# A change to a kernel

A Trainium2 kernel in raw Bass. Each change is traced through the code before it is run; then its result is given, and at the end why.

## The inputs

From the reference program:

~~~python
kernel_name = 'mk_seq_preln_d2_jaxref_r8_9f8cfd'
~~~

The reference program's inputs, by name, type and shape:

~~~text
L0_attn_x: float32 [4, 512, 256]
L0_attn_q_kernel: float32 [16, 256, 128]
L0_attn_kv_kernel: float32 [2, 8, 256, 128]
L0_attn_out_kernel: float32 [16, 128, 256]
L0_attn_q_norm_scale: float32 [128]
L0_attn_k_norm_scale: float32 [128]
L0_ffn_gate_w: float32 [16, 256]
L0_ffn_w1: float32 [16, 352, 256]
L0_ffn_w2: float32 [16, 256, 176]
L0_ffn_shared_w1: float32 [704, 256]
L0_ffn_shared_w2: float32 [256, 352]
L1_attn_Wq: float32 [256, 256]
L1_attn_Wk: float32 [256, 256]
L1_attn_Wv: float32 [256, 256]
L1_attn_Wo: float32 [256, 256]
L1_attn_bo: float32 [256]
L1_ffn_w1: float32 [1024, 256]
L1_ffn_b1: float32 [1024]
L1_ffn_w2: float32 [256, 1024]
L1_ffn_b2: float32 [256]
~~~

## The kernel

This version passes the check below. Parts that the changes do not touch are left out, as marked.

~~~python
from contextlib import ExitStack
import concourse.bass as bass
from concourse import mybir
F32 = mybir.dt.float32
F32R = mybir.dt.float32r
BF16 = mybir.dt.bfloat16
ALU = mybir.AluOpType
ACT = mybir.ActivationFunctionType
AX = mybir.AxisListType
P = 128
BATCHES, SEQ, D = 4, 512, 256
TT = SEQ // P
KT = D // P
NTILES = BATCHES * TT
LN_EPS = 1e-5
HEADS0, KV0, HD0 = 16, 8, 128
RMS_EPS = 1e-6
ATTN_SCALE0 = 0.08838834764831845
GROUPS = KV0
STEPS = GROUPS * TT
RAW_RING, QK_RING = 10, 4
LAST_LAG = 8
EXPERTS, INTER, TOP_K, SHARED = 16, 176, 6, 352
FEATS = EXPERTS * INTER + SHARED
FT = -(-FEATS // P)
W1_PIECE = 5
PIECE = 32
HEADS1, HD1 = 16, 16
PAIRS = HEADS1 // 2
VW = 32
MAX_ROW = 48
SCALE1 = 0.25
DFF = 1024
HT = DFF // P
ROUTE = 22
NORMED = PAIRS // 2 + TT
QUANT_EPS = 1e-8
def build(nc, dram, out):
    with ExitStack() as ctx:
        def sem(name):
            return ctx.enter_context(nc.semaphore(name))
        def sb(name, shape, dt=F32, where=None):
            return (where or ctx).enter_context(nc.sbuf_tensor(name, shape, dt))
        ps = ctx.enter_context(nc.psum_tensor("ps", [P, 8, 512], F32))
        x_res = sb("x_res", [P, NTILES, D])
        xn = sb("xn", [P, TT, D])
        xnT = sb("xnT", [P, KT, SEQ])
        yT = sb("yT", [P, KT, SEQ])
        ident = sb("ident", [P, P])
        bn_st = sb("bn_st", [P, TT, 6])
        bn_mv = sb("bn_mv", [P, TT, 2])
        ln_ve = sb("ln_ve", [P, TT])
        ln_rs = sb("ln_rs", [P, TT])
# ... lines 54 to 107 left out
        wq1 = sb("wq1", [P, KT, PAIRS, P], where=part_c)
        wk1 = sb("wk1", [P, KT, PAIRS, P], where=part_c)
# ... lines 110 to 113 left out
        stack = sb("stack", [P, 4], where=part_c)
        v1 = sb("v1", [P, TT, HEADS1 * VW], where=part_c)
        qhi = sb("qhi", [P, 2, SEQ], F32R, part_c)
        khi = sb("khi", [P, 2, SEQ], F32R, part_c)
        qst = sb("qst", [P, 2, SEQ], F32R, part_c)
        kst = sb("kst", [P, 3, SEQ], F32R, part_c)
        qsm = sb("qsm", [P, 2, SEQ], F32R, part_c)
        nm1 = sb("nm1", [P, 2, TT, P], where=part_c)
        pT1 = sb("pT1", [P, 2, 4, TT, SEQ], where=part_c)
        oT1 = sb("oT1", [P, 2, SEQ], where=part_c)
        oinv = sb("oinv", [P, 2, TT, 4], where=part_c)
        otok = sb("otok", [P, TT, D], where=part_c)
# ... lines 126 to 155 left out
        ln_stats, ln_aggr, ln_var = sem("ln_stats"), sem("ln_aggr"), sem("ln_var")
        ln_rstd, xn_ready = sem("ln_rstd"), sem("xn_ready")
        xn_turned, xnT_ready = sem("xn_turned"), sem("xnT_ready")
        tables_scaled = sem("tables_scaled")
        projected, raw_kept, squared = sem("projected"), sem("raw_kept"), sem("squared")
# ... lines 161 to 167 left out
        out0_ready, out0_added = sem("out0_ready"), sem("out0_added")
# ... lines 169 to 171 left out
        gu_ready, silu_ready, gated_ready = sem("gu_ready"), sem("silu_ready"), sem("gated_ready")
        c_ready, act_ready, y_used = sem("c_ready"), sem("act_ready"), sem("y_used")
        yT_ready, y_turned, y_added = sem("yT_ready"), sem("y_turned"), sem("y_added")
        c_consts_ready = sem("c_consts_ready")
        v_ready, v_kept = sem("v_ready"), sem("v_kept")
        qk1_ready, qk1_hi, qk1_stacked = sem("qk1_ready"), sem("qk1_hi"), sem("qk1_stacked")
        s1_ready, s1_max = sem("s1_ready"), sem("s1_max")
        m_turned, qsm_ready = sem("m_turned"), sem("qsm_ready")
        st_ready, p1_ready = sem("st_ready"), sem("p1_ready")
        o1_ready, oT1_kept, o1_turned = sem("o1_ready"), sem("oT1_kept"), sem("o1_turned")
        o1_inv, o1_normed = sem("o1_inv"), sem("o1_normed")
        on_turned, oTn_ready, out1_ready, out1_added = (
            sem("on_turned"), sem("oTn_ready"), sem("out1_ready"), sem("out1_added"))
# ... lines 185 to 187 left out
        def wait(eng, s, value):
            if not (isinstance(value, int) and value <= 0):
                eng.wait_ge(s, value)
# ... lines 191 to 224 left out
        def _(pool):
            nc.gpsimd.memset(minus_half[:], -0.5).then_inc(half_set, 1)
            nc.gpsimd.memset(eps_sum[:], HD0 * RMS_EPS).then_inc(half_set, 1)
            pool.dma_start(ident_b[:], dram["c_ident"]).then_inc(masks_loaded, 16)
            pool.dma_start(window[:], dram["c_window"]).then_inc(masks_loaded, 16)
            pool.wait_ge(half_set, 2)
            def rstd(i):
                pool.wait_ge(ln_var, i + 1)
                nc.gpsimd.tensor_tensor(ln_rs[:], ln_ve[:], minus_half[:, 0:TT], ALU.pow).then_inc(ln_rstd, 1)
            with pool.Fori(0, BATCHES) as b:
                rstd(b)
                for n in range(STEPS):
                    k, s = b * STEPS + n, n % 2
                    pool.wait_ge(summed, k + 1)
                    if n >= 2:
                        pool.wait_ge(qk_normed, k - 1)
                    nc.gpsimd.tensor_tensor(msq[:, s, :], ssum[:, s, :], eps_sum[:], ALU.add).then_inc(meaned, 1)
                    pool.wait_ge(meaned, k + 1)
                    nc.gpsimd.tensor_tensor(rms[:, s, :], msq[:, s, :], minus_half[:, 0:3],
                                            ALU.pow).then_inc(rms_ready, 1)
                    pool.wait_ge(roped, k + 1)
                    nc.gpsimd.tensor_tensor(rot[:, s, :], rope1[:, s, :], rope2[:, s, :],
                                            ALU.add).then_inc(rotated, 1)
            pool.wait_ge(out0_added, BATCHES * TT)
            pool.dma_start(sel[:], dram["c_sel"]).then_inc(sel_loaded, 16)
            for part in range(1, 4):
                with pool.Fori(0, BATCHES) as b:
                    rstd(b + part * BATCHES)
        @block.vector
        def _(dve):
            V = nc.vector
            def layer_norm(i, b):
                for t in range(TT):
                    V.bn_stats(bn_st[:, t, :], x_res[:, bass.ds(b * TT + t, 1), :].rearrange("p a d -> p (a d)")
                               ).then_inc(ln_stats, 1)
                dve.wait_ge(ln_stats, i * TT + TT)
                V.memset(spare[:, 0:1], 0.0)
                for t in range(TT):
                    V.bn_aggr(bn_mv[:, t, :], bn_st[:, t, :]).then_inc(ln_aggr, 1)
                dve.wait_ge(ln_aggr, i * TT + TT)
                V.tensor_scalar(ln_ve[:], bn_mv[:, :, 1], LN_EPS, None, ALU.add).then_inc(ln_var, 1)
                dve.wait_ge(ln_rstd, i + 1)
                dve.wait_ge(xn_turned, i * KT + 1)
                for t in range(TT):
                    V.tensor_scalar(xn[:, t, :], x_res[:, bass.ds(b * TT + t, 1), :].rearrange("p a d -> p (a d)"),
                                    bn_mv[:, t, 0:1], ln_rs[:, t:t + 1],
                                    ALU.subtract, ALU.mult).then_inc(xn_ready, 1)
            def x_tile(b, t):
                return x_res[:, bass.ds(b * TT + t, 1), :].rearrange("p a d -> p (a d)")
# ... lines 274 to 280 left out
            for h in range(3):
                sc = qks[:, h:h + 1, :].to_broadcast((P, TT, P))
                lo, hi = sc[:, :, 0:H2], sc[:, :, H2:HD0]
                V.tensor_tensor(cos3[:, :, h, :], cos_in[:], sc, ALU.mult).then_inc(tables_scaled, 1)
                V.tensor_tensor(sin3[:, :, h, 0:H2], sin_in[:, :, 0:H2], hi, ALU.mult).then_inc(tables_scaled, 1)
                V.tensor_tensor(sin3[:, :, h, H2:HD0], sin_in[:, :, H2:HD0], lo, ALU.mult).then_inc(tables_scaled, 1)
            dve.wait_ge(tables_scaled, 11)
            dve.wait_ge(x_loaded, 16)
            with dve.Fori(0, BATCHES) as b:
                layer_norm(b, b)
                for n in range(STEPS + LAST_LAG):
                    k0 = b * STEPS
                    if 6 <= n < STEPS + 6:
                        m = n - 6
                        k, s, w = k0 + m, m % 2, (P if m % TT == 0 else 2 * P)
                        dve.wait_ge(prob_ready, k + 1)
                        V.reciprocal(rsums[:, s, :], psums[:, s, :]).then_inc(inv_ready, 1)
                        dve.wait_ge(inv_ready, k + 1)
                        if m >= 2:
# ... lines 300 to 349 left out
            def add_turned(i, b):
                for t in range(TT):
                    if t % 2 == 0:
                        dve.wait_ge(y_turned, i * 2 + t // 2 + 1)
                    V.tensor_tensor(x_tile(b, t), ps[:, 4 + t // 2, (t % 2) * D:(t % 2 + 1) * D], x_tile(b, t),
                                    ALU.add).then_inc(y_added, 1)
                dve.wait_ge(y_added, i * TT + TT)
# ... lines 357 to 362 left out
            with dve.Fori(0, BATCHES) as b:
                layer_norm(b + BATCHES, b)
                links = [0]
                def link(ins, wait_now=True):
                    links[0] += 1
                    ins.then_inc(route_step, 1)
                    if wait_now:
                        dve.wait_ge(route_step, b * ROUTE + (4 + links[0]))
# ... lines 371 to 396 left out
                for j in range(FT):
                    k = b * FT + j
                    dve.wait_ge(silu_ready, k + 1)
                    V.tensor_tensor(gated[:, j % 2, :], ps[:, 2 + j % 2, :], sg[:, j % 2, :], ALU.mult
                                    ).then_inc(gated_ready, 1)
                    dve.wait_ge(gated_ready, k + 1)
                    dve.wait_ge(c_ready, k + 1)
                    if j >= 3:
# ... lines 405 to 407 left out
                add_turned(b, b)
            V.memset(nm1[:], 0.0).then_inc(c_consts_ready, 1)
            dve.wait_ge(c_consts_ready, 1)
            dve.wait_ge(wc_loaded, 7 * 16)
            with dve.Fori(0, BATCHES) as b:
                layer_norm(b + 2 * BATCHES, b)
                for t in range(TT):
                    dve.wait_ge(v_ready, b * TT + t + 1)
                    V.tensor_tensor(v1[:, t, :], ps[:, t % 2, :], vones[:], ALU.add).then_inc(v_kept, 1)
                for n in range(PAIRS + 4):
                    if n < PAIRS:
                        k = b * PAIRS + n
                        dve.wait_ge(qk1_hi, 2 * (k + 1))
                        if n >= 2:
                            dve.wait_ge(qsm_ready, k - 1)
                        V.scalar_tensor_tensor(qst[:, n % 2, :], qhi[:, n % 2, :], stack[:, 0:1], ps[:, 0, :],
                                               ALU.mult, ALU.add).then_inc(qk1_stacked, 1)
                        if n >= 3:
                            dve.wait_ge(st_ready, (k - 2) * 2 * TT)
                        V.scalar_tensor_tensor(kst[:, n % 3, :], khi[:, n % 2, :], stack[:, 1:2], ps[:, 1, :],
                                               ALU.mult, ALU.add).then_inc(qk1_stacked, 1)
                    if n >= 5 and n % 2 == 1:
                        u = (n - 5) // 2
                        k = b * (PAIRS // 2) + u
                        dve.wait_ge(o1_turned, k + 1)
                        o4 = ps[:, 7, :].rearrange("p (t h c) -> p t h c", t=TT, h=4)
                        V.reciprocal(oinv[:, u % 2, :, :], o4[:, :, :, HD1]).then_inc(o1_inv, 1)
                        dve.wait_ge(o1_inv, k + 1)
                        V.tensor_tensor(otok[:, :, u * 4 * HD1:(u + 1) * 4 * HD1].rearrange("p t (h c) -> p t h c", h=4),
                                        o4[:, :, :, 0:HD1],
                                        oinv[:, u % 2, :, :].unsqueeze(3).to_broadcast((P, TT, 4, HD1)),
                                        ALU.mult).then_inc(o1_normed, 1)
                    if 1 <= n <= PAIRS:
                        m = n - 1
                        k = b * PAIRS + m
                        for i in range(2 * TT):
                            h, t = i // TT, i % TT
                            dve.wait_ge(s1_ready, k * 2 * TT + i + 1)
                            col = 64 * h + MAX_ROW
                            V.tensor_reduce(nm1[:, m % 2, t, col:col + 1], ps[:, 2 + i % 2, :], AX.X, ALU.max,
                                            negate=True).then_inc(s1_max, 1)
                        dve.wait_ge(m_turned, k + 1)
                        if m >= 2:
                            dve.wait_ge(st_ready, (k - 1) * 2 * TT)
                        V.tensor_tensor(qsm[:, m % 2, :], ps[:, 7, :], qst[:, m % 2, :], ALU.add
                                        ).then_inc(qsm_ready, 1)
                for t in range(TT):
                    dve.wait_ge(out1_ready, b * TT + t + 1)
                    V.tensor_tensor(x_tile(b, t), ps[:, 2 + t, 0:D], x_tile(b, t),
                                    ALU.add).then_inc(o1_normed, 1)
                    dve.wait_ge(o1_normed, b * NORMED + PAIRS // 2 + t + 1)
                    V.tensor_tensor(x_tile(b, t), x_tile(b, t), bo1[:], ALU.add).then_inc(out1_added, 1)
# ... lines 460 to 479 left out
            with dve.Fori(0, BATCHES) as b:
                layer_norm(b + 3 * BATCHES, b)
                add_turned(b + BATCHES, b)
        @block.scalar
        def _(act):
            A = nc.scalar.activation
            def keep_xnT(i):
                for c in range(KT):
                    act.wait_ge(xn_turned, i * KT + c + 2)
                    A(xnT[:, c, :], ps[:, c, :], ACT.Copy).then_inc(xnT_ready, 1)
            with act.Fori(0, BATCHES) as b:
                keep_xnT(b)
                k0 = b * STEPS
                for n in range(STEPS + LAST_LAG):
                    if n < STEPS:
                        k, s = k0 + n, n % 2
                        act.wait_ge(projected, k + 1)
                        A(raw[:, n % RAW_RING, :], ps[:, s, :], ACT.Copy).then_inc(raw_kept, 1)
                        if n >= 2:
                            act.wait_ge(summed, k - 1)
                        A(sq[:, s, :], ps[:, s, 0:3 * P], ACT.Square).then_inc(squared, 1)
                    if n >= 8:
                        m = n - 8
                        g, t = m // TT, m % TT
                        act.wait_ge(attended, k0 + m + 1)
                        A(encT[:, 2 * g:2 * g + 2, t * P:(t + 1) * P],
                          ps[:, 6, 0:2 * P].rearrange("p (h f) -> p h f", h=2), ACT.Copy).then_inc(enc_ready, 1)
# ... lines 507 to 521 left out
            with act.Fori(0, BATCHES) as b:
                keep_xnT(b + BATCHES)
                act.wait_ge(route_step, b * ROUTE + 4 + 2)
                A(gexp[:], lg[:], ACT.Exp).then_inc(gate_exp, 1)
                for j in range(FT):
                    k = b * FT + j
                    act.wait_ge(gu_ready, k + 1)
                    if j >= 2:
                        act.wait_ge(gated_ready, k - 1)
                    A(sg[:, j % 2, :], ps[:, j % 2, :], ACT.Silu).then_inc(silu_ready, 1)
                act.wait_ge(y_used, b * FT + FT)
                for c in range(KT):
                    A(yT[:, c, :], ps[:, 4 + c, :], ACT.Copy).then_inc(yT_ready, 1)
            act.wait_ge(wc_loaded, 7 * 16)
            with act.Fori(0, BATCHES) as b:
                keep_xnT(b + 2 * BATCHES)
                for n in range(PAIRS + 3):
                    if n < PAIRS:
                        k = b * PAIRS + n
                        act.wait_ge(qk1_ready, k + 1)
                        if n >= 2:
                            act.wait_ge(qk1_stacked, 2 * (k - 1))
                        A(qhi[:, n % 2, :], ps[:, 0, :], ACT.Copy).then_inc(qk1_hi, 1)
                        A(khi[:, n % 2, :], ps[:, 1, :], ACT.Identity, bias=stack[:, 2:3]).then_inc(qk1_hi, 1)
                    if n >= 4 and n % 2 == 0:
                        u = (n - 4) // 2
                        k = b * (PAIRS // 2) + u
                        act.wait_ge(o1_ready, k + 1)
                        if u >= 2:
                            act.wait_ge(o1_turned, k - 1)
                        A(oT1[:, u % 2, :], ps[:, 6, :], ACT.Copy).then_inc(oT1_kept, 1)
                    if 2 <= n < PAIRS + 2:
                        m = n - 2
                        k = b * PAIRS + m
                        u = m // 2
                        if m >= 4:
                            act.wait_ge(o1_ready, b * (PAIRS // 2) + u - 1)
                        for i in range(2 * TT):
                            h, c = i // TT, i % TT
                            act.wait_ge(st_ready, k * 2 * TT + i + 1)
                            A(pT1[:, u % 2, 2 * (m % 2) + h, c, :], ps[:, 4 + i % 2, :], ACT.Exp, scale=SCALE1
                              ).then_inc(p1_ready, 1)
                act.wait_ge(on_turned, b + 1)
                for c in range(KT):
                    A(oTn[:, c, :], ps[:, c, :], ACT.Copy).then_inc(oTn_ready, 1)
            act.wait_ge(wd_loaded, 4 * 16)
            with act.Fori(0, BATCHES) as b:
                keep_xnT(b + 3 * BATCHES)
                for f in range(HT):
                    k = b * HT + f
                    act.wait_ge(h_ready, k + 1)
                    if f >= 3:
                        act.wait_ge(h_used, k - 2)
                    A(hact[:, f % 3, :], ps[:, 2 + f % 2, :], ACT.Gelu, bias=b1m[:, f:f + 1]).then_inc(h_act, 1)
                act.wait_ge(h_used, b * HT + HT)
                for c in range(KT):
                    A(yT[:, c, :], ps[:, 6 + c, :], ACT.Identity, bias=b2m[:, c:c + 1]).then_inc(yT_ready, 1)
        @block.tensor
        def _(pe):
            MM, T = nc.tensor.matmul, nc.tensor.transpose
            def turn_xn(i):
                pe.wait_ge(xn_ready, i * TT + TT)
                for c in range(KT):
                    for t in range(TT):
                        ins = T(ps[:, c, t * P:(t + 1) * P], xn[:, t, c * P:(c + 1) * P], ident[:])
                    ins.then_inc(xn_turned, 1)
            def turn_y(i):
                pe.wait_ge(yT_ready, i * KT + KT)
                for t in range(TT):
                    for c in range(KT):
                        ins = T(ps[:, 4 + t // 2, (t % 2) * D + c * P:(t % 2) * D + (c + 1) * P],
                                yT[:, c, t * P:(t + 1) * P], ident[:])
                    if t % 2 == 1:
                        ins.then_inc(y_turned, 1)
            pe.wait_ge(consts_loaded, 16)
            pe.wait_ge(masks_loaded, 32)
            with pe.Fori(0, BATCHES) as b:
                turn_xn(b)
                pe.wait_ge(xnT_ready, b * KT + KT)
                k0 = b * STEPS
                for n in range(STEPS + LAST_LAG):
# ... lines 603 to 623 left out
                    if 2 <= n < STEPS + 2:
# ... lines 625 to 673 left out
            pe.wait_ge(wb_loaded, 2 * 16)
            with pe.Fori(0, BATCHES) as b:
                turn_xn(b + BATCHES)
                pe.wait_ge(xnT_ready, (b + BATCHES) * KT + KT)
                for t in range(TT):
                    for c in range(KT):
# ... lines 680 to 682 left out
                for j in range(FT + 2):
# ... lines 684 to 694 left out
                    if j == 1:
# ... lines 696 to 713 left out
            pe.wait_ge(wc_loaded, 7 * 16)
            pe.wait_ge(c_consts_ready, 1)
            with pe.Fori(0, BATCHES) as b:
                turn_xn(b + 2 * BATCHES)
                pe.wait_ge(xnT_ready, (b + 2 * BATCHES) * KT + KT)
                for t in range(TT):
                    if t >= 2:
# ... lines 721 to 726 left out
                for n in range(PAIRS + 4):
                    kb = b * PAIRS
                    kq = b * (PAIRS // 2)
                    if n < PAIRS:
                        k = kb + n
                        if n >= 1:
                            pe.wait_ge(qk1_stacked, 2 * k)
                        for bank, w in ((0, wq1), (1, wk1)):
                            for c in range(KT):
                                ins = MM(ps[:, bank, :], w[:, c, n, :], xnT[:, c, :], start=c == 0, stop=c == KT - 1)
                        ins.then_inc(qk1_ready, 1)
                    if n >= 4 and n % 2 == 0 and (n - 4) // 2 < PAIRS // 2:
                        u = (n - 4) // 2
                        pe.wait_ge(p1_ready, (kb + 2 * u + 2) * 2 * TT)
                        if u >= 1:
                            pe.wait_ge(oT1_kept, kq + u)
                        for c in range(TT):
                            for h in range(4):
                                col = (4 * u + h) * VW
                                ins = MM(ps[VW * h:VW * (h + 1), 6, :], v1[:, c, col:col + VW],
                                         pT1[:, u % 2, h, c, :], start=c == 0, stop=c == TT - 1,
                                         tile_position=(0, VW * h), skip_group_check=True)
                        ins.then_inc(o1_ready, 1)
                    if n >= 5 and n % 2 == 1:
                        u = (n - 5) // 2
                        pe.wait_ge(oT1_kept, kq + u + 1)
                        pe.wait_ge(qsm_ready, kb + min(n - 1, PAIRS))
                        if u >= 1:
                            pe.wait_ge(o1_normed, b * NORMED + u)
                        for t in range(TT):
                            ins = T(ps[:, 7, t * P:(t + 1) * P], oT1[:, u % 2, t * P:(t + 1) * P], ident[:])
                        ins.then_inc(o1_turned, 1)
                    for i in range(2 * TT):
                        h, t = i // TT, i % TT
                        rows = slice(64 * h, 64 * h + 64)
                        if 1 <= n <= PAIRS:
                            m = n - 1
                            k = kb + m
                            if i == 0:
                                pe.wait_ge(qk1_stacked, 2 * (k + 1))
                            if m >= 1 or i >= 2:
                                pe.wait_ge(s1_max, k * 2 * TT + i - 1)
                            MM(ps[:, 2 + i % 2, :], qst[rows, m % 2, t * P:(t + 1) * P], kst[rows, m % 3, :],
                               start=True, stop=True).then_inc(s1_ready, 1)
                        if 2 <= n <= PAIRS + 1:
                            m = n - 2
                            k = kb + m
                            if i == 0:
                                pe.wait_ge(qsm_ready, k + 1)
                            if m >= 1 or i >= 2:
                                pe.wait_ge(p1_ready, k * 2 * TT + i - 1)
                            MM(ps[:, 4 + i % 2, :], kst[rows, m % 3, t * P:(t + 1) * P], qsm[rows, m % 2, :],
                               start=True, stop=True).then_inc(st_ready, 1)
                    if 1 <= n <= PAIRS:
                        m = n - 1
                        k = kb + m
                        pe.wait_ge(s1_max, (k + 1) * 2 * TT)
                        if m >= 1:
                            pe.wait_ge(qsm_ready, k)
                        if n >= 5 and n % 2 == 1:
                            pe.wait_ge(o1_normed, b * NORMED + (n - 5) // 2 + 1)
                        for t in range(TT):
                            ins = T(ps[:, 7, t * P:(t + 1) * P], nm1[:, m % 2, t, :], ident[:])
                        ins.then_inc(m_turned, 1)
                pe.wait_ge(o1_normed, b * NORMED + PAIRS // 2)
                for c in range(KT):
                    for t in range(TT):
# ... lines 794 to 801 left out
            pe.wait_ge(quant_step, 3)
            MM(ps[:, 6, 0:2], ones[:], wabs[:], start=True, stop=True).then_inc(wabs_summed, 1)
            pe.wait_ge(quantized, 2)
            with pe.Fori(0, BATCHES) as b:
                turn_xn(b + 3 * BATCHES)
                pe.wait_ge(xnT_ready, (b + 3 * BATCHES) * KT + KT)
                for f in range(HT + 1):
                    k = b * HT + f
# ... lines 810 to 816 left out
                    if f >= 1:
# ... lines 818 to 824 left out
def kernel(**inputs):
# ... lines 826 to 828 left out
    def tiles(a, k):
        return np.ascontiguousarray(a.reshape(k, P, -1).transpose(1, 0, 2))
# ... lines 831 to 881 left out
    stack = np.zeros((2, 64, 4), np.float32)
# ... lines 883 to 888 left out
    for name, a in arrays.items():
        a = np.ascontiguousarray(a)
        feeds[f"in_{name}"] = a
        dram[name] = nc.dram_tensor(f"in_{name}", a.shape, mybir.dt.from_np(a.dtype), kind="ExternalInput").ap()
    out = nc.dram_tensor("out_x", (BATCHES, SEQ, D), F32, kind="ExternalOutput").ap()
# ... lines 894 to 897 left out
~~~

## The check

Each version is built for the chip and then run in the instruction-level simulator with its race detector on. The run must end, and the outputs must be finite and agree with the reference within bounds. A version can fail by a data race, a semaphore race, a deadlock, NaN or inf, wrong values, a read of memory that it has not written, or a refusal by the build. The simulator fills memory that was never written with NaN and refuses most reads of bytes that still belong to an earlier tile.

## Change 1, to the kernel above

~~~diff
--- before.py
+++ after.py
@@ -231,9 +231,11 @@
             def rstd(i):
                 pool.wait_ge(ln_var, i + 1)
                 nc.gpsimd.tensor_tensor(ln_rs[:], ln_ve[:], minus_half[:, 0:TT], ALU.pow).then_inc(ln_rstd, 1)
+            rstd(0)
             with pool.Fori(0, BATCHES) as b:
-                rstd(b)
                 for n in range(STEPS):
+                    if n == STEPS // 2 + 1:
+                        rstd(b + 1)
                     k, s = b * STEPS + n, n % 2
                     pool.wait_ge(summed, k + 1)
                     if n >= 2:
@@ -249,28 +251,27 @@
             pool.dma_start(sel[:], dram["c_sel"]).then_inc(sel_loaded, 16)
             for part in range(1, 4):
                 with pool.Fori(0, BATCHES) as b:
-                    rstd(b + part * BATCHES)
+                    rstd(b + part * BATCHES + 1)
         @block.vector
         def _(dve):
             V = nc.vector
-            def layer_norm(i, b):
-                for t in range(TT):
-                    V.bn_stats(bn_st[:, t, :], x_res[:, bass.ds(b * TT + t, 1), :].rearrange("p a d -> p (a d)")
-                               ).then_inc(ln_stats, 1)
+            def x_tile(b, t):
+                return x_res[:, bass.ds(b * TT + t, 1), :].rearrange("p a d -> p (a d)")
+            def norm_stats(i, b):
+                for t in range(TT):
+                    V.bn_stats(bn_st[:, t, :], x_tile(b, t)).then_inc(ln_stats, 1)
                 dve.wait_ge(ln_stats, i * TT + TT)
                 V.memset(spare[:, 0:1], 0.0)
                 for t in range(TT):
                     V.bn_aggr(bn_mv[:, t, :], bn_st[:, t, :]).then_inc(ln_aggr, 1)
                 dve.wait_ge(ln_aggr, i * TT + TT)
                 V.tensor_scalar(ln_ve[:], bn_mv[:, :, 1], LN_EPS, None, ALU.add).then_inc(ln_var, 1)
+            def norm_apply(i, b):
                 dve.wait_ge(ln_rstd, i + 1)
                 dve.wait_ge(xn_turned, i * KT + 1)
                 for t in range(TT):
-                    V.tensor_scalar(xn[:, t, :], x_res[:, bass.ds(b * TT + t, 1), :].rearrange("p a d -> p (a d)"),
-                                    bn_mv[:, t, 0:1], ln_rs[:, t:t + 1],
+                    V.tensor_scalar(xn[:, t, :], x_tile(b, t), bn_mv[:, t, 0:1], ln_rs[:, t:t + 1],
                                     ALU.subtract, ALU.mult).then_inc(xn_ready, 1)
-            def x_tile(b, t):
-                return x_res[:, bass.ds(b * TT + t, 1), :].rearrange("p a d -> p (a d)")
             V.memset(spare[:, 0:1], 0.0).then_inc(xn_turned, 1)
             dve.wait_ge(tables_loaded, 4 * 16)
             V.tensor_scalar(qks[:, 0:2, :], qks[:, 0:2, :], ATTN_SCALE0 * HD0 ** 0.5, None, ALU.mult
@@ -286,10 +287,16 @@
                 V.tensor_tensor(sin3[:, :, h, H2:HD0], sin_in[:, :, H2:HD0], lo, ALU.mult).then_inc(tables_scaled, 1)
             dve.wait_ge(tables_scaled, 11)
             dve.wait_ge(x_loaded, 16)
+            norm_stats(0, 0)
+            norm_apply(0, 0)
             with dve.Fori(0, BATCHES) as b:
-                layer_norm(b, b)
+                following = (b + 1) % BATCHES
                 for n in range(STEPS + LAST_LAG):
                     k0 = b * STEPS
+                    if n == STEPS // 2:
+                        norm_stats(b + 1, following)
+                    if n == STEPS // 2 + 2:
+                        norm_apply(b + 1, following)
                     if 6 <= n < STEPS + 6:
                         m = n - 6
                         k, s, w = k0 + m, m % 2, (P if m % TT == 0 else 2 * P)
@@ -361,7 +368,7 @@
             V.memset(comb[:, :, EXPERTS:EXPERTS + 1], 1.0).then_inc(route_step, 1)
             dve.wait_ge(route_step, 4)
             with dve.Fori(0, BATCHES) as b:
-                layer_norm(b + BATCHES, b)
+                following = (b + 1) % BATCHES
                 links = [0]
                 def link(ins, wait_now=True):
                     links[0] += 1
@@ -396,6 +403,10 @@
                 assert links[0] == ROUTE, links
                 for j in range(FT):
                     k = b * FT + j
+                    if j == FT // 2:
+                        norm_stats(b + BATCHES + 1, following)
+                    if j == FT // 2 + 2:
+                        norm_apply(b + BATCHES + 1, following)
                     dve.wait_ge(silu_ready, k + 1)
                     V.tensor_tensor(gated[:, j % 2, :], ps[:, 2 + j % 2, :], sg[:, j % 2, :], ALU.mult
                                     ).then_inc(gated_ready, 1)
@@ -410,47 +421,53 @@
             dve.wait_ge(c_consts_ready, 1)
             dve.wait_ge(wc_loaded, 7 * 16)
             with dve.Fori(0, BATCHES) as b:
-                layer_norm(b + 2 * BATCHES, b)
+                following = (b + 1) % BATCHES
                 for t in range(TT):
                     dve.wait_ge(v_ready, b * TT + t + 1)
                     V.tensor_tensor(v1[:, t, :], ps[:, t % 2, :], vones[:], ALU.add).then_inc(v_kept, 1)
                 for n in range(PAIRS + 4):
-                    if n < PAIRS:
-                        k = b * PAIRS + n
-                        dve.wait_ge(qk1_hi, 2 * (k + 1))
-                        if n >= 2:
-                            dve.wait_ge(qsm_ready, k - 1)
-                        V.scalar_tensor_tensor(qst[:, n % 2, :], qhi[:, n % 2, :], stack[:, 0:1], ps[:, 0, :],
-                                               ALU.mult, ALU.add).then_inc(qk1_stacked, 1)
-                        if n >= 3:
-                            dve.wait_ge(st_ready, (k - 2) * 2 * TT)
-                        V.scalar_tensor_tensor(kst[:, n % 3, :], khi[:, n % 2, :], stack[:, 1:2], ps[:, 1, :],
-                                               ALU.mult, ALU.add).then_inc(qk1_stacked, 1)
-                    if n >= 5 and n % 2 == 1:
-                        u = (n - 5) // 2
-                        k = b * (PAIRS // 2) + u
-                        dve.wait_ge(o1_turned, k + 1)
-                        o4 = ps[:, 7, :].rearrange("p (t h c) -> p t h c", t=TT, h=4)
-                        V.reciprocal(oinv[:, u % 2, :, :], o4[:, :, :, HD1]).then_inc(o1_inv, 1)
-                        dve.wait_ge(o1_inv, k + 1)
-                        V.tensor_tensor(otok[:, :, u * 4 * HD1:(u + 1) * 4 * HD1].rearrange("p t (h c) -> p t h c", h=4),
-                                        o4[:, :, :, 0:HD1],
-                                        oinv[:, u % 2, :, :].unsqueeze(3).to_broadcast((P, TT, 4, HD1)),
-                                        ALU.mult).then_inc(o1_normed, 1)
-                    if 1 <= n <= PAIRS:
-                        m = n - 1
-                        k = b * PAIRS + m
-                        for i in range(2 * TT):
+                    kb, kq = b * PAIRS, b * (PAIRS // 2)
+                    if n == 5:
+                        norm_stats(b + 2 * BATCHES + 1, following)
+                    if n == 6:
+                        norm_apply(b + 2 * BATCHES + 1, following)
+                    for i in range(2 * TT):
+                        if 1 <= n <= PAIRS:
+                            m = n - 1
                             h, t = i // TT, i % TT
-                            dve.wait_ge(s1_ready, k * 2 * TT + i + 1)
+                            dve.wait_ge(s1_ready, (kb + m) * 2 * TT + i + 1)
                             col = 64 * h + MAX_ROW
                             V.tensor_reduce(nm1[:, m % 2, t, col:col + 1], ps[:, 2 + i % 2, :], AX.X, ALU.max,
                                             negate=True).then_inc(s1_max, 1)
-                        dve.wait_ge(m_turned, k + 1)
-                        if m >= 2:
-                            dve.wait_ge(st_ready, (k - 1) * 2 * TT)
-                        V.tensor_tensor(qsm[:, m % 2, :], ps[:, 7, :], qst[:, m % 2, :], ALU.add
-                                        ).then_inc(qsm_ready, 1)
+                        if i == 0 and 2 <= n <= PAIRS + 1:
+                            m = n - 2
+                            k = kb + m
+                            dve.wait_ge(m_turned, k + 1)
+                            if m >= 2:
+                                dve.wait_ge(st_ready, (k - 1) * 2 * TT)
+                            V.tensor_tensor(qsm[:, m % 2, :], ps[:, 7, :], qst[:, m % 2, :], ALU.add
+                                            ).then_inc(qsm_ready, 1)
+                        if i == 5 and n < PAIRS:
+                            k = kb + n
+                            dve.wait_ge(qk1_hi, 2 * (k + 1))
+                            if n >= 2:
+                                dve.wait_ge(qsm_ready, k - 1)
+                            V.scalar_tensor_tensor(qst[:, n % 2, :], qhi[:, n % 2, :], stack[:, 0:1], ps[:, 0, :],
+                                                   ALU.mult, ALU.add).then_inc(qk1_stacked, 1)
+                            if n >= 3:
+                                dve.wait_ge(st_ready, (k - 2) * 2 * TT)
+                            V.scalar_tensor_tensor(kst[:, n % 3, :], khi[:, n % 2, :], stack[:, 1:2], ps[:, 1, :],
+                                                   ALU.mult, ALU.add).then_inc(qk1_stacked, 1)
+                        if i == 5 and n >= 5 and n % 2 == 1:
+                            u = (n - 5) // 2
+                            dve.wait_ge(o1_turned, kq + u + 1)
+                            o4 = ps[:, 6, :].rearrange("p (t h c) -> p t h c", t=TT, h=4)
+                            V.reciprocal(oinv[:, u % 2, :, :], o4[:, :, :, HD1]).then_inc(o1_inv, 1)
+                            dve.wait_ge(o1_inv, kq + u + 1)
+                            V.tensor_tensor(
+                                otok[:, :, u * 4 * HD1:(u + 1) * 4 * HD1].rearrange("p t (h c) -> p t h c", h=4),
+                                o4[:, :, :, 0:HD1], oinv[:, u % 2, :, :].unsqueeze(3).to_broadcast((P, TT, 4, HD1)),
+                                ALU.mult).then_inc(o1_normed, 1)
                 for t in range(TT):
                     dve.wait_ge(out1_ready, b * TT + t + 1)
                     V.tensor_tensor(x_tile(b, t), ps[:, 2 + t, 0:D], x_tile(b, t),
@@ -478,7 +495,9 @@
                 V.scalar_tensor_tensor(tern[i], flat[i], whalf[:, i:i + 1], wneg[:, i, :], ALU.is_gt, ALU.subtract
                                        ).then_inc(quantized, 1)
             with dve.Fori(0, BATCHES) as b:
-                layer_norm(b + 3 * BATCHES, b)
+                with_next = (b + 1) % BATCHES
+                norm_stats(b + 3 * BATCHES + 1, with_next)
+                norm_apply(b + 3 * BATCHES + 1, with_next)
                 add_turned(b + BATCHES, b)
         @block.scalar
         def _(act):
@@ -487,8 +506,8 @@
                 for c in range(KT):
                     act.wait_ge(xn_turned, i * KT + c + 2)
                     A(xnT[:, c, :], ps[:, c, :], ACT.Copy).then_inc(xnT_ready, 1)
+            keep_xnT(0)
             with act.Fori(0, BATCHES) as b:
-                keep_xnT(b)
                 k0 = b * STEPS
                 for n in range(STEPS + LAST_LAG):
                     if n < STEPS:
@@ -498,6 +517,8 @@
                         if n >= 2:
                             act.wait_ge(summed, k - 1)
                         A(sq[:, s, :], ps[:, s, 0:3 * P], ACT.Square).then_inc(squared, 1)
+                    if n == STEPS + 2:
+                        keep_xnT(b + 1)
                     if n >= 8:
                         m = n - 8
                         g, t = m // TT, m % TT
@@ -520,7 +541,6 @@
                         A(qkT[:, m % QK_RING, :, :], ps[:, 2, 0:3 * P].rearrange("p (h f) -> p h f", h=3), ACT.Copy
                           ).then_inc(qkT_ready, 1)
             with act.Fori(0, BATCHES) as b:
-                keep_xnT(b + BATCHES)
                 act.wait_ge(route_step, b * ROUTE + 4 + 2)
                 A(gexp[:], lg[:], ACT.Exp).then_inc(gate_exp, 1)
                 for j in range(FT):
@@ -529,50 +549,50 @@
                     if j >= 2:
                         act.wait_ge(gated_ready, k - 1)
                     A(sg[:, j % 2, :], ps[:, j % 2, :], ACT.Silu).then_inc(silu_ready, 1)
+                keep_xnT(b + BATCHES + 1)
                 act.wait_ge(y_used, b * FT + FT)
                 for c in range(KT):
                     A(yT[:, c, :], ps[:, 4 + c, :], ACT.Copy).then_inc(yT_ready, 1)
             act.wait_ge(wc_loaded, 7 * 16)
             with act.Fori(0, BATCHES) as b:
-                keep_xnT(b + 2 * BATCHES)
                 for n in range(PAIRS + 3):
-                    if n < PAIRS:
-                        k = b * PAIRS + n
-                        act.wait_ge(qk1_ready, k + 1)
-                        if n >= 2:
-                            act.wait_ge(qk1_stacked, 2 * (k - 1))
-                        A(qhi[:, n % 2, :], ps[:, 0, :], ACT.Copy).then_inc(qk1_hi, 1)
-                        A(khi[:, n % 2, :], ps[:, 1, :], ACT.Identity, bias=stack[:, 2:3]).then_inc(qk1_hi, 1)
+                    kb, kq = b * PAIRS, b * (PAIRS // 2)
+                    for i in range(2 * TT):
+                        if 2 <= n <= PAIRS + 1:
+                            m = n - 2
+                            h, c, u = i // TT, i % TT, m // 2
+                            if m >= 4 and i == 0:
+                                act.wait_ge(o1_ready, kq + u - 1)
+                            act.wait_ge(st_ready, (kb + m) * 2 * TT + i + 1)
+                            A(pT1[:, u % 2, 2 * (m % 2) + h, c, :], ps[:, 4 + i % 2, :], ACT.Exp, scale=SCALE1
+                              ).then_inc(p1_ready, 1)
+                        if n < PAIRS and i == 3:
+                            k = kb + n
+                            act.wait_ge(qk1_ready, k + 1)
+                            if n >= 2:
+                                act.wait_ge(qk1_stacked, 2 * (k - 1))
+                            A(qhi[:, n % 2, :], ps[:, 0, :], ACT.Copy).then_inc(qk1_hi, 1)
+                            A(khi[:, n % 2, :], ps[:, 1, :], ACT.Identity, bias=stack[:, 2:3]).then_inc(qk1_hi, 1)
                     if n >= 4 and n % 2 == 0:
                         u = (n - 4) // 2
-                        k = b * (PAIRS // 2) + u
-                        act.wait_ge(o1_ready, k + 1)
+                        act.wait_ge(o1_ready, kq + u + 1)
                         if u >= 2:
-                            act.wait_ge(o1_turned, k - 1)
+                            act.wait_ge(o1_turned, kq + u - 1)
                         A(oT1[:, u % 2, :], ps[:, 6, :], ACT.Copy).then_inc(oT1_kept, 1)
-                    if 2 <= n < PAIRS + 2:
-                        m = n - 2
-                        k = b * PAIRS + m
-                        u = m // 2
-                        if m >= 4:
-                            act.wait_ge(o1_ready, b * (PAIRS // 2) + u - 1)
-                        for i in range(2 * TT):
-                            h, c = i // TT, i % TT
-                            act.wait_ge(st_ready, k * 2 * TT + i + 1)
-                            A(pT1[:, u % 2, 2 * (m % 2) + h, c, :], ps[:, 4 + i % 2, :], ACT.Exp, scale=SCALE1
-                              ).then_inc(p1_ready, 1)
+                    if n == PAIRS + 1:
+                        keep_xnT(b + 2 * BATCHES + 1)
                 act.wait_ge(on_turned, b + 1)
                 for c in range(KT):
                     A(oTn[:, c, :], ps[:, c, :], ACT.Copy).then_inc(oTn_ready, 1)
             act.wait_ge(wd_loaded, 4 * 16)
             with act.Fori(0, BATCHES) as b:
-                keep_xnT(b + 3 * BATCHES)
                 for f in range(HT):
                     k = b * HT + f
                     act.wait_ge(h_ready, k + 1)
                     if f >= 3:
                         act.wait_ge(h_used, k - 2)
                     A(hact[:, f % 3, :], ps[:, 2 + f % 2, :], ACT.Gelu, bias=b1m[:, f:f + 1]).then_inc(h_act, 1)
+                keep_xnT(b + 3 * BATCHES + 1)
                 act.wait_ge(h_used, b * HT + HT)
                 for c in range(KT):
                     A(yT[:, c, :], ps[:, 6 + c, :], ACT.Identity, bias=b2m[:, c:c + 1]).then_inc(yT_ready, 1)
@@ -595,8 +615,8 @@
                         ins.then_inc(y_turned, 1)
             pe.wait_ge(consts_loaded, 16)
             pe.wait_ge(masks_loaded, 32)
+            turn_xn(0)
             with pe.Fori(0, BATCHES) as b:
-                turn_xn(b)
                 pe.wait_ge(xnT_ready, b * KT + KT)
                 k0 = b * STEPS
                 for n in range(STEPS + LAST_LAG):
@@ -621,6 +641,9 @@
                             ins = MM(ps[:, n % 2, :], xnT[:, c, t * P:(t + 1) * P], wqkv[:, c, g, :],
                                      start=c == 0, stop=c == KT - 1)
                         ins.then_inc(projected, 1)
+                    if n == STEPS:
+                        pe.wait_ge(squared, k0 + STEPS)
+                        turn_xn(b + 1)
                     if 2 <= n < STEPS + 2:
                         m = n - 2
                         k = k0 + m
@@ -671,9 +694,9 @@
                         ins = MM(ps[:, 5 + t % 2 * 2, 0:D], encT[:, h, t * P:(t + 1) * P], wo0[:, h, :],
                                  start=h == 0, stop=h == HEADS0 - 1)
                     ins.then_inc(out0_ready, 1)
+                pe.wait_ge(out0_added, b * TT + TT)
             pe.wait_ge(wb_loaded, 2 * 16)
             with pe.Fori(0, BATCHES) as b:
-                turn_xn(b + BATCHES)
                 pe.wait_ge(xnT_ready, (b + BATCHES) * KT + KT)
                 for t in range(TT):
                     for c in range(KT):
@@ -692,6 +715,9 @@
                                 ins = MM(ps[:, 2 * half + j % 2, :], w1moe[:, j, c, half, :], xnT[:, c, :],
                                          start=c == 0, stop=c == KT - 1)
                         ins.then_inc(gu_ready, 1)
+                    if j == FT:
+                        pe.wait_ge(gated_ready, b * FT + FT)
+                        turn_xn(b + BATCHES + 1)
                     if j == 1:
                         pe.wait_ge(route_step, b * ROUTE + 4 + 16)
                         for t in range(TT):
@@ -711,10 +737,10 @@
                                      start=m == 0, stop=m == FT - 1)
                         ins.then_inc(y_used, 1)
                 turn_y(b)
+                pe.wait_ge(y_added, b * TT + TT)
             pe.wait_ge(wc_loaded, 7 * 16)
             pe.wait_ge(c_consts_ready, 1)
             with pe.Fori(0, BATCHES) as b:
-                turn_xn(b + 2 * BATCHES)
                 pe.wait_ge(xnT_ready, (b + 2 * BATCHES) * KT + KT)
                 for t in range(TT):
                     if t >= 2:
@@ -725,70 +751,72 @@
                     ins.then_inc(v_ready, 1)
                 pe.wait_ge(v_kept, b * TT + TT)
                 for n in range(PAIRS + 4):
-                    kb = b * PAIRS
-                    kq = b * (PAIRS // 2)
-                    if n < PAIRS:
-                        k = kb + n
-                        if n >= 1:
-                            pe.wait_ge(qk1_stacked, 2 * k)
-                        for bank, w in ((0, wq1), (1, wk1)):
-                            for c in range(KT):
-                                ins = MM(ps[:, bank, :], w[:, c, n, :], xnT[:, c, :], start=c == 0, stop=c == KT - 1)
-                        ins.then_inc(qk1_ready, 1)
-                    if n >= 4 and n % 2 == 0 and (n - 4) // 2 < PAIRS // 2:
-                        u = (n - 4) // 2
-                        pe.wait_ge(p1_ready, (kb + 2 * u + 2) * 2 * TT)
-                        if u >= 1:
-                            pe.wait_ge(oT1_kept, kq + u)
-                        for c in range(TT):
-                            for h in range(4):
-                                col = (4 * u + h) * VW
-                                ins = MM(ps[VW * h:VW * (h + 1), 6, :], v1[:, c, col:col + VW],
-                                         pT1[:, u % 2, h, c, :], start=c == 0, stop=c == TT - 1,
-                                         tile_position=(0, VW * h), skip_group_check=True)
-                        ins.then_inc(o1_ready, 1)
-                    if n >= 5 and n % 2 == 1:
-                        u = (n - 5) // 2
-                        pe.wait_ge(oT1_kept, kq + u + 1)
-                        pe.wait_ge(qsm_ready, kb + min(n - 1, PAIRS))
-                        if u >= 1:
-                            pe.wait_ge(o1_normed, b * NORMED + u)
-                        for t in range(TT):
-                            ins = T(ps[:, 7, t * P:(t + 1) * P], oT1[:, u % 2, t * P:(t + 1) * P], ident[:])
-                        ins.then_inc(o1_turned, 1)
-                    for i in range(2 * TT):
-                        h, t = i // TT, i % TT
-                        rows = slice(64 * h, 64 * h + 64)
-                        if 1 <= n <= PAIRS:
+                    kb, kq = b * PAIRS, b * (PAIRS // 2)
+                    for i in range(2 * TT + 2):
+                        if n == PAIRS + 1 and i == 0:
+                            pe.wait_ge(qk1_stacked, 2 * (kb + PAIRS))
+                            turn_xn(b + 2 * BATCHES + 1)
+                        if 1 <= n <= PAIRS and i < 2 * TT:
                             m = n - 1
                             k = kb + m
+                            h, t = i // TT, i % TT
+                            rows = slice(64 * h, 64 * h + 64)
                             if i == 0:
                                 pe.wait_ge(qk1_stacked, 2 * (k + 1))
                             if m >= 1 or i >= 2:
                                 pe.wait_ge(s1_max, k * 2 * TT + i - 1)
                             MM(ps[:, 2 + i % 2, :], qst[rows, m % 2, t * P:(t + 1) * P], kst[rows, m % 3, :],
                                start=True, stop=True).then_inc(s1_ready, 1)
-                        if 2 <= n <= PAIRS + 1:
+                        if i == 0 and 2 <= n <= PAIRS + 1:
                             m = n - 2
                             k = kb + m
-                            if i == 0:
+                            pe.wait_ge(s1_max, (k + 1) * 2 * TT)
+                            if m >= 1:
+                                pe.wait_ge(qsm_ready, k)
+                            for t in range(TT):
+                                ins = T(ps[:, 7, t * P:(t + 1) * P], nm1[:, m % 2, t, :], ident[:])
+                            ins.then_inc(m_turned, 1)
+                        if n < PAIRS and i < 2 * KT:
+                            k = kb + n
+                            if n >= 1 and i == 0:
+                                pe.wait_ge(qk1_stacked, 2 * k)
+                            bank, c = i // KT, i % KT
+                            ins = MM(ps[:, bank, :], (wq1, wk1)[bank][:, c, n, :], xnT[:, c, :],
+                                     start=c == 0, stop=c == KT - 1)
+                            if i == 2 * KT - 1:
+                                ins.then_inc(qk1_ready, 1)
+                        if 2 <= n <= PAIRS + 1 and i >= 2:
+                            m, e = n - 2, i - 2
+                            k = kb + m
+                            h, t = e // TT, e % TT
+                            rows = slice(64 * h, 64 * h + 64)
+                            if e == 0:
                                 pe.wait_ge(qsm_ready, k + 1)
-                            if m >= 1 or i >= 2:
-                                pe.wait_ge(p1_ready, k * 2 * TT + i - 1)
-                            MM(ps[:, 4 + i % 2, :], kst[rows, m % 3, t * P:(t + 1) * P], qsm[rows, m % 2, :],
+                            if m >= 1 or e >= 2:
+                                pe.wait_ge(p1_ready, k * 2 * TT + e - 1)
+                            MM(ps[:, 4 + e % 2, :], kst[rows, m % 3, t * P:(t + 1) * P], qsm[rows, m % 2, :],
                                start=True, stop=True).then_inc(st_ready, 1)
-                    if 1 <= n <= PAIRS:
-                        m = n - 1
-                        k = kb + m
-                        pe.wait_ge(s1_max, (k + 1) * 2 * TT)
-                        if m >= 1:
-                            pe.wait_ge(qsm_ready, k)
-                        if n >= 5 and n % 2 == 1:
-                            pe.wait_ge(o1_normed, b * NORMED + (n - 5) // 2 + 1)
-                        for t in range(TT):
-                            ins = T(ps[:, 7, t * P:(t + 1) * P], nm1[:, m % 2, t, :], ident[:])
-                        ins.then_inc(m_turned, 1)
+                        if n >= 4 and n % 2 == 0 and 4 <= i < 4 + TT:
+                            u, c = (n - 4) // 2, i - 4
+                            if c == 0:
+                                pe.wait_ge(p1_ready, (kb + 2 * u + 2) * 2 * TT)
+                                if u >= 1:
+                                    pe.wait_ge(o1_normed, b * NORMED + u)
+                            for h in range(4):
+                                col = (4 * u + h) * VW
+                                ins = MM(ps[VW * h:VW * (h + 1), 6, :], v1[:, c, col:col + VW],
+                                         pT1[:, u % 2, h, c, :], start=c == 0, stop=c == TT - 1,
+                                         tile_position=(0, VW * h), skip_group_check=True)
+                            if c == TT - 1:
+                                ins.then_inc(o1_ready, 1)
+                        if n >= 5 and n % 2 == 1 and i == 3:
+                            u = (n - 5) // 2
+                            pe.wait_ge(oT1_kept, kq + u + 1)
+                            for t in range(TT):
+                                ins = T(ps[:, 6, t * P:(t + 1) * P], oT1[:, u % 2, t * P:(t + 1) * P], ident[:])
+                            ins.then_inc(o1_turned, 1)
                 pe.wait_ge(o1_normed, b * NORMED + PAIRS // 2)
+                pe.wait_ge(xnT_ready, (b + 2 * BATCHES + 2) * KT)
                 for c in range(KT):
                     for t in range(TT):
                         ins = T(ps[:, c, t * P:(t + 1) * P], otok[:, t, c * P:(c + 1) * P], ident[:])
@@ -799,11 +827,11 @@
                         ins = MM(ps[:, 2 + t, 0:D], oTn[:, c, t * P:(t + 1) * P],
                                  wo1[:, c, :], start=c == 0, stop=c == KT - 1)
                     ins.then_inc(out1_ready, 1)
+                pe.wait_ge(out1_added, b * TT + TT)
             pe.wait_ge(quant_step, 3)
             MM(ps[:, 6, 0:2], ones[:], wabs[:], start=True, stop=True).then_inc(wabs_summed, 1)
             pe.wait_ge(quantized, 2)
             with pe.Fori(0, BATCHES) as b:
-                turn_xn(b + 3 * BATCHES)
                 pe.wait_ge(xnT_ready, (b + 3 * BATCHES) * KT + KT)
                 for f in range(HT + 1):
                     k = b * HT + f
@@ -814,6 +842,8 @@
                             ins = MM(ps[:, 2 + f % 2, :], wt1[:, c, f * P:(f + 1) * P], xnT[:, c, :],
                                      start=c == 0, stop=c == KT - 1)
                         ins.then_inc(h_ready, 1)
+                    if f == HT:
+                        turn_xn(b + 3 * BATCHES + 1)
                     if f >= 1:
                         m = f - 1
                         pe.wait_ge(h_act, k)
@@ -822,6 +852,7 @@
                                      start=m == 0, stop=m == HT - 1)
                         ins.then_inc(h_used, 1)
                 turn_y(b + BATCHES)
+                pe.wait_ge(y_added, (b + BATCHES) * TT + TT)
 def kernel(**inputs):
     import numpy as np
     import concourse.bacc as bacc
~~~

### Trace

1. Hunks in order.
 - Pool: `rstd(0)` moves before the loop, `rstd(b + 1)` goes to n=17, later parts use `rstd(b + part * BATCHES + 1)`. Touches ln_ve, ln_rs, ln_var, ln_rstd.
 - DVE: `layer_norm` splits into `norm_stats` and `norm_apply`, on batch `following`. Part A has them at n=16 and n=18, part B at j=12 and j=14, part C at n=5 and n=6, part D at the loop head.
 - DVE part C: reduces, qsm, qst/kst and reciprocal are interleaved by i; o4 moves from bank 7 to bank 6.
 - ACT: `keep_xnT(0)` is hoisted, later ones moved into the preceding batch. Part C interleaves Exp with qhi/khi.
 - PE: `turn_xn` is hoisted likewise (banks 0, 1), with new waits on squared, gated_ready, qk1_stacked, out0_added, y_added, out1_added and xnT_ready. Part C is interleaved; the oT1 transposes go to bank 6; the nm1 transposes go one n later.

2. Counts of the norm chain. Pool runs rstd 0, then 1..4, 5..8, 9..12, 13..16. DVE runs i=0, 1..4 (A), 5..8 (B), 9..12 (C), 13..16 (D). PE and ACT have the same indices. xn_turned starts at 1 from the memset and is 1+2(i+1) after turn i. `xn_turned, i * KT + 1` for i=5 is 11, which is turn 4 complete, so xn is free. `i * KT + c + 2` is 12 and 13 for i=5. PE at part B b=0 wants xnT_ready 4*2+2=10, and keep_xnT(4) brings 10. In part D b=3 it wants 32, brought by keep_xnT(15). Turn 16 is surplus but complete on all four engines.

3. Is the right x normalised? In A at b=3, following=0, and batch 0 got its out0 additions in iteration 0. B and C are the same at b=3. For b<3, batch b+1 was finished by the previous part. In D, batch b+1 is read before its own addition. The surplus i=16 reads batch 0 and feeds nothing.

4. Part A cycle? DVE n=18 waits ln_rstd, and Pool reaches rstd(b+1) only after its step 16, which needs roped for step 16 from DVE by n=17. The DVE lines for summed and roped are left out, so their lag is not readable. PE turns normalised q/k at m = n-2, which is compatible with a lag of at most one. No printed line makes a cycle.

5. Part A banks 0 and 1. At n=32 PE does `pe.wait_ge(squared, k0 + STEPS)`, and ACT issues Square after Copy from the same bank in a strict FIFO, so both readers are done. ACT reaches Square(31) at its n=31 without anything from PE n=32. xn_ready came from DVE n=18. ACT writes xnT at n=34, after turn_xn, which follows every projection in PE order. The Trainium skill's TensorE page says matmuls complete in program order.

6. Removed implied waits. The old turn_xn at the loop head waited for DVE to end the previous batch. Now `pe.wait_ge(out0_added, b * TT + TT)` ends each PE batch. ACT's raw slots 0 and 1 at the next batch wait `projected`, issued after that. Pool's msq/rms slots at n=0,1 have no qk_normed wait, and lost the ln_var wait at the head. They still wait `summed, k + 1` of the new batch, which needs squared, projected, then out0_added of the old batch. Ordered.

7. Part B. FEATS=16*176+352=3168, FT=25. PE at j=25 waits gated_ready 25. DVE j=24 issues it after `silu_ready` 25, whose gu_ready comes from PE j=24. DVE must first finish j=23, with c_ready 24; its PE producer is in left-out lines, with y two behind and FT+2 trips, so c at j-1 fits and gives c 23 at PE j=24. gated_ready 25 clears banks 0,1 of ACT readers. ACT sg slots 0,1 in the next batch are covered by route_step of that batch, after all gated of the old one. `y_added, b * TT + TT` covers banks 4,5.

8. Part C, n=0. q/k MMs at i=0..3 fill banks 0,1 after v_kept. ACT at i=3 makes qhi/khi; DVE at i=5 makes qst[0], kst[0], stacked=2.
 n=1: s1(m=0) waits stacked 2, banks 2,3. At i=7 it wants s1_max 6, and DVE's reduce i=5 stands before the i=5 block, so no cycle. For b>0 banks 2,3 are free by `out1_added`.

9. n=2. s1(m=1,i=0) waits s1_max 7, the last bank-2 reduce. Then nm1[0] is transposed after s1_max 8. DVE does reduce i=0 and then qsm(0) on m_turned 1; PE's st e=0 at i=2 waits qsm_ready 1. DVE i=5 waits qk1_hi 6, from ACT i=3 after Exp 3. That needs st e=3, at PE i=5, whose s1 there wants s1_max 12, reduce i=3. All precede DVE's block. st e=7 is at PE i=9, wanting p1_ready 6.

10. Delayed transposes: are nm1, qst, kst, qsm reused too soon? nm1[0] is rewritten by m=2 at n=3, after m_turned 1 was awaited at n=2. qst[0] is rewritten at n=2 i=5 after qsm_ready 1, which follows all s1(m=0) and qsm(0). kst[0] at n=3 waits st_ready 8, complete in PE n=2. qsm[0] for m=2 waits st_ready 8. Bank 7 transposes for m wait qsm_ready k, so m-1 was read.

11. Bank 6 now serves both o1 and its transpose. n=4: o1(u=0) at i=4..7 waits p1_ready 16, reached in ACT n=3. ACT copies it after its n=4 loop. n=5 i=3: PE waits oT1_kept 1 and transposes into bank 6. DVE n=5 i=5 reads it and gives o1_normed 1. n=6 i=4: o1(u=1) waits `b * NORMED + u` = 1. So PE, ACT, PE, DVE, PE are strictly ordered. The old qsm_ready wait in that block served bank 7 and is no longer needed. Each column group's start=True at c=0 resets its own quadrant; the s1 and st MMs between its parts go to other banks.

12. oT1 slot at u=2: `kq + u - 1` = 1, the transpose of u=0. pT1 at m=4 waits o1_ready 1. Both hold. Row-group matmuls of different 64-row halves into one bank (i=2, i=4) stay separated by s1_max or p1_ready.

13. n=7 on DVE has both i=5 blocks. qk1_hi for n=7 needs PE i=5; PE i=3 needs oT1_kept 2 from ACT n=6. o1_turned 2 is from PE i=3. No cycle. n=9: PE waits stacked 2*(kb+8), turns xn into banks 0,1; xn_ready came from DVE n=6. Last q/k MM was n=7, so xnT is free; ACT keeps it after n=9. n=10: o1(u=3), and ACT's last trip copies it. n=11: transposed, normed 4. The otok transposes reuse banks 0,1 after xnT_ready (b+10)*2, exactly keep_xnT(b+9).

14. Part D. At f=8 turn_xn writes banks 0,1, unused otherwise there; h is in 2,3, y in 6,7, turn_y in 4,5. ACT's f=7 needs h_used m=5, issued at PE f=6. keep_xnT comes before the wait for the last h_used, and turn_xn before that matmul, so no cycle. `(b + BATCHES) * TT + TT` matches add_turned.

15. Operands keep their engines: Pool never touches PSUM, each DVE op reads at most one PSUM tensor, and no SBUF is added. Weighing: no fault found. The riskiest new access is the oT1 transpose in bank 6 between ACT's copy and the next o1, closed by oT1_kept and `pe.wait_ge(o1_normed, b * NORMED + u)`. The remaining risk is the unseen DVE lag in part A, which would be a deadlock. The forecast is a pass.

Verdict before the run: it passes the check (chance of passing: 84 in 100).

### Result

The version passed the check.

## Why change 1 passed

A near version failed with a data race:

~~~text
PsumBankConflict: PSUM bank conflict (core 0): PE WRITE(ps) and the earlier DVE READ(ps) both use PSUM bank 7, partitions 0-31, and nothing orders them: the earlier instruction is DVE instruction #1378 and engine PE is only synchronized with DVE instructions through #1376.
Prior Instruction I-1306 : DVE TensorTensor out=[dt.float32@x_res_set:R[DVE_tmp_1311][[4096, 128], [1, 256]]] in=[dt.float32@ps_set+3584:[[4096, 128], [1, 256]], dt.float32@x_res_set:R[DVE_tmp_1311][[4096, 128], [1, 256]]] op=AluOpType.add  update:S[out0_added]++1
[cut]
~~~

From that version to this one (the hunks that bear on the fault; 15 others are left out):

~~~diff
--- before.py
+++ after.py
@@ -613,6 +616,6 @@
             pe.wait_ge(consts_loaded, 16)
             pe.wait_ge(masks_loaded, 32)
+            turn_xn(0)
             with pe.Fori(0, BATCHES) as b:
-                turn_xn(b)
                 pe.wait_ge(xnT_ready, b * KT + KT)
                 k0 = b * STEPS
@@ -639,4 +642,7 @@
                                      start=c == 0, stop=c == KT - 1)
                         ins.then_inc(projected, 1)
+                    if n == STEPS:
+                        pe.wait_ge(squared, k0 + STEPS)
+                        turn_xn(b + 1)
                     if 2 <= n < STEPS + 2:
                         m = n - 2
@@ -689,7 +695,7 @@
                                  start=h == 0, stop=h == HEADS0 - 1)
                     ins.then_inc(out0_ready, 1)
+                pe.wait_ge(out0_added, b * TT + TT)
             pe.wait_ge(wb_loaded, 2 * 16)
             with pe.Fori(0, BATCHES) as b:
-                turn_xn(b + BATCHES)
                 pe.wait_ge(xnT_ready, (b + BATCHES) * KT + KT)
                 for t in range(TT):
~~~

The risk is PE running ahead of DVE once the normalisation moves earlier. In the first kernel `layer_norm(b, b)` stood after the previous batch's residual additions on DVE. The wait on `xn_ready` in `turn_xn` at PE's loop head therefore implied that those additions were done. With `norm_apply(b + 1, following)` at n=18, `xn_ready` is reached long before them and implies nothing about them.

The near version kept PE's `turn_xn` at the loop heads. The only other wait printed there is on `xnT_ready`, which ACT raises, and it had no wait on `out0_added` at the batch end. Its DVE lines are not printed; that its normalisation was already moved ahead is inferred from the message, since otherwise `xn_ready` would have covered #1378. Its message names a DVE addition with `update:S[out0_added]++1` that reads `ps_set+3584`. That is 7 × 512, bank 7, which `5 + t % 2 * 2` gives for odd t. PE then writes bank 7 while synchronized only through DVE #1376, not #1378. The PE write's own line is cut, so which later instruction it is stays open.

This version ends each part A batch on PE with `pe.wait_ge(out0_added, b * TT + TT)`, so no later PE write can overtake those reads. The waits on `y_added` and `out1_added` do likewise for the other parts; their absence alone is not run.

The rule is in the message and the PSUM skill page: two engines on one bank and quadrant need an ordering.

On a chip. No chip run of this version is shown, and a pass in the simulator leaves that open.

The trace in hindsight. The forecast was right. Step 6 decided it: the removed head wait is replaced by `out0_added`. Step 14 is false where it says "ACT's f=7 needs h_used m=5, issued at PE f=6": the wait is `k - 2` = 5, the fifth increment, m=4, issued at PE f=5. The absence of a cycle there stands. Step 6 names only raw slots 0 and 1, though `RAW_RING` is 10; the same wait covers all ten. Steps 4 and 7 rested on left-out lines: the roped and summed lag, "PE turns normalised q/k at m = n-2", and the place of c. The pass settles that neither deadlocks in the simulator.

To carry over. When a producer's work is moved ahead of the consumer reads that used to precede it on the same engine, list what its semaphore silently implied. Check that the other engine is now ordered after those PSUM reads before it writes their banks again.
